# A change to a kernel

A Trainium2 kernel in Tile for eight cores. Each change is traced through the code before it is run; then its result is given, and at the end why.

## The inputs

From the reference program:

~~~python
kernel_name = 'mk_cond_resid_d1_seqx_r2_4806c4'
_drawn_inputs = setup_float32
def setup_float32(seed: int=0):
    np.random.seed(seed)
    _w = jnp.asarray
    def _rec_inputs():
        import jax
        import jax.numpy as jnp
        _rk = jax.random.key(0)
        x = 0.000341 + 1 * jax.random.normal(jax.random.fold_in(_rk, 1), (4, 1024, 512), jnp.float32)
        _lenS = 1024 - jax.random.randint(jax.random.fold_in(_rk, 7), (4,), 0, max(1, 1024 // 4) + 1, jnp.int32)
        _lenS2 = 1024 - jax.random.randint(jax.random.fold_in(_rk, 8), (4,), 0, max(1, 1024 // 4) + 1, jnp.int32)
        cond_512 = -0.003599 + 1.01223 * jax.random.normal(jax.random.fold_in(_rk, 11), (4, 256), jnp.float32)
        return (x, cond_512)
    x, cond_512 = _rec_inputs()
    def _L0_cond_setup():
        import jax, jax.numpy as jnp
        import numpy as np
        B, L, D = (8, 1024, 512)
        key = jax.random.key(0)
        k0, k1, k2, k3 = jax.random.split(key, 4)
        hidden0 = jax.random.normal(k0, (B, D // 2), dtype=jnp.float32)
        hidden1 = jax.random.normal(k1, (B, D // 2), dtype=jnp.float32)
        x = jax.random.normal(k2, (B, L, D), dtype=jnp.float32)
        W = jax.random.normal(k3, (3 * D, D), dtype=jnp.float32) * (1.0 / np.sqrt(3 * D))
        b = jnp.zeros((D,), dtype=jnp.float32)
        return {'hidden0': hidden0, 'hidden1': hidden1, 'x': x, 'W': W, 'b': b}
    _L0_cond_all = _L0_cond_setup()
    _L0_cond_in = {k: v for k, v in _L0_cond_all.items() if k in ('W', 'b')}
    del _L0_cond_all
    return {'x': x, 'cond_512': cond_512, 'L0_cond_W': _L0_cond_in['W'], 'L0_cond_b': _L0_cond_in['b']}
def setup_float32(seed=0):
    import zlib
    import numpy as np
    out = dict(_drawn_inputs(seed))
    spreads = {'L0_cond_b': (0.0, 0.1)}
    factors = {}
    for name, (base, spread) in spreads.items():
        noise = np.random.default_rng([zlib.crc32(name.encode()), seed]).standard_normal(out[name].shape)
        drawn = base * np.exp(spread * noise) if base else spread * noise
        out[name] = jnp.asarray(drawn.astype(out[name].dtype))
    for name, factor in factors.items():
        out[name] = (out[name] * factor).astype(out[name].dtype)
    return out
def setup_inputs():
    return {k: jnp.asarray(v).astype(jnp.bfloat16) for k, v in setup_float32(0).items()}
~~~

## The kernel

This version passes the check below.

~~~python
from concourse import bass, mybir
from concourse.libnrt import (
    PhysicalAddress,
    get_dma_mask_from_physical,
    logical_to_physical_core_id,
)
from concourse.masks import make_identity
BF = mybir.dt.bfloat16
F32 = mybir.dt.float32
ALU = mybir.AluOpType
AX = mybir.AxisListType
ET = mybir.EngineType
NB, L, D = 4, 1024, 512
H = D // 2
P = 128
R = 64
RC = 8
XG = [[0], [1], [2], [3]]
POOL_STORES = {(0, 0): (0, [0], 1), (1, 1): (1, [0], None)}
BYJ = [True, True, False, False]
JGROUPS = [[0], [1], [2, 3], [4, 5], [6, 7]]
TGROUPS = [[0], [1], [2, 3], [4, 5], [6, 7]]
PAIRS = [[0, 1], [4, 5], [2, 3], [6, 7]]
def input_shard_spec():
    return {
        "x": (None, ("core_a", "core_b"), None),
        "cond_512": (None, ("core_a", "core_b")),
        "L0_cond_W": (None, "hbm"),
        "L0_cond_b": ("hbm",),
    }
def _phys(arm, rank):
    return logical_to_physical_core_id(arm.logical - arm.logical % 8 + rank, arm.node_id_4)
def _mask(src, dst):
    return get_dma_mask_from_physical(src, dst)
def _popcount(m):
    return bin(m).count("1")
def kernel(tc, ins, outs):
    nc = tc.nc
    x, cond, W, b = ins["x"], ins["cond_512"], ins["L0_cond_W"], ins["L0_cond_b"]
    out = outs[0]
    nx = len(XG)
    slot_of = {}
    k = nx + 2
    for t in range(NB):
        for j in range(2) if BYJ[t] else [None]:
            for grp in JGROUPS if BYJ[t] else TGROUPS:
                if grp != [0]:
                    for r in grp:
                        slot_of[t, j, r] = k
                    k += 1
    nsems = k
    with (
        tc.tile_pool(name="const", bufs=1) as const,
        tc.tile_pool(name="work", bufs=1) as work,
        tc.tile_pool(name="psT", bufs=3, space=bass.MemoryType.PSUM) as psT,
        tc.tile_pool(name="psM", bufs=3, space=bass.MemoryType.PSUM) as psM,
        tc.tile_pool(name="psS", bufs=1, space=bass.MemoryType.PSUM) as psS,
        tc.manual_schedule(engines={ET.PE, ET.SP, ET.DVE, ET.Activation, ET.Pool}),
    ):
        xt = [const.tile([P, 2, D], BF, name=f"x{t}") for t in range(NB)]
        w2 = const.tile([P, 4, H], BF, name="w2")
        w1 = const.tile([P, 4, H], BF, name="w1")
        w3 = const.tile([P, H], BF, name="w3")
        c4 = const.tile([NB, 2, 64], BF, name="c4")
        cT = const.tile([P, NB], BF, name="cT")
        bcol = const.tile([P, 2], BF, name="bcol")
        ones = const.tile([P, RC], BF, name="ones")
        junk = const.tile([P, 512], BF, name="junk")
        ident_t = const.tile([P, P], BF, name="ident")
        ident = ident_t[:]
        F = [4 * len(gr) for gr in XG] + [2 * NB]
        PB = [const.tile([P, 4, 2, F[i]], BF if i < nx else F32, name=f"pb{i}") for i in range(nx + 1)]
        pay = [const.tile([P, F[i]], BF if i < nx else F32, name=f"pay{i}") for i in range(nx + 1)]
        O = [[const.tile([P, 2, 2, H], BF, name=f"o{t}_{g}") for g in range(4)] for t in range(NB)]
        def load_x(eng, t):
            eng.dma_start(out=xt[t][:], in_=x[t].rearrange("(p j) k -> p j k", j=2))
        nc.vector.memset(junk[:], 0.0)
        nc.vector.memset(ident, 0.0)
        nc.vector.memset(ones[:], 1.0 / L)
        def warm(n, k=512):
            for w in range(n):
                wps = psM.tile([P, 512], F32, name="ps")
                nc.tensor.matmul(wps[:, 0:k], lhsT=junk[:, 0:P], rhs=junk[:, 0:k], start=True, stop=True)
        def colsum_part(cs, i, js):
            (t,) = XG[i]
            for c in range(4):
                for j in js:
                    nc.tensor.matmul(cs[:, c, :], lhsT=xt[t][:, j, c::4], rhs=ones[:], start=(j == js[0]), stop=(j == js[-1]))
        cs0 = psS.tile([P, 4, RC], F32, name="cs")
        x0 = x[0].rearrange("(p j) k -> p j k", j=2)
        w1v = W[0:D, :].rearrange("(p c) n -> p c n", c=4)
        for arm in tc.SwitchCoreId([ET.SP, ET.PE, ET.Pool], n=128):
            h, g = arm.logical % 2, (arm.logical % 8) // 2
            nc.sync.dma_start(out=xt[0][:, h, :], in_=x0[:, h, :])
            nc.sync.dma_start(out=xt[0][:, 1 - h, :], in_=x0[:, 1 - h, :])
            nc.gpsimd.dma_start(out=w3[:], in_=W[2 * D : 3 * D, :].rearrange("(k g q) n -> g k q n", k=2, g=4)[g])
            nc.sync.dma_start(out=c4[:], in_=cond[:, :].unsqueeze(1).to_broadcast([NB, 2, 64]))
            nc.sync.dma_start(out=w2[:], in_=W[D : 2 * D, :].rearrange("(p c) n -> p c n", c=4))
            nc.sync.dma_start(out=bcol[:], in_=b[:].rearrange("(o p) -> p o", o=2), allow_slow_non_contiguous=True)
            nc.sync.dma_start(out=w1[:, 0:2, :], in_=w1v[:, 0:2, :])
            nc.sync.dma_start(out=w1[:, 2:4, :], in_=w1v[:, 2:4, :])
            warm(4)
            warm(1, 128)
            colsum_part(cs0, 0, [h])
        with tc.collective(
            replica_groups=[list(range(8))],
            shared_outs=[p[:] for p in PB] + [o[:, :, 1, :] if g == 0 else o[:] for oo in O for g, o in enumerate(oo)],
            sems=nsems,
        ) as cc:
            LS = cc.sems[nx + 1]
            make_identity(nc, ident, nomemset=True)
            pid_v = nc.vector.partition_id()
            hv = pid_v % 2
            hcol = hv * H
            xTs, pss, pbTs, pbSs, bTs, mts, late, css = {}, {}, {}, {}, {}, {}, {}, {}
            pcs = const.tile([P, 2, NB], F32, name="pcs")
            def colsum(i):
                if i == 0:
                    css[i] = cs0
                    return
                css[i] = psS.tile([P, 4, RC], F32, name="cs")
                colsum_part(css[i], i, [0] if i == 1 else [0, 1])
            def gate():
                nc.vector.memset(xt[1][0:1, 0, 0:1], 0.0)
                for arm in tc.SwitchCoreId([ET.SP], n=128):
                    for s in range(2):
                        j = s ^ (arm.logical % 2)
                        nc.sync.dma_start(out=xt[1][:, s, :], in_=x[1].rearrange("(p j) k -> p j k", j=2)[:, j, :])
                load_x(nc.sync, 2)
            def load_last():
                for arm in tc.SwitchCoreId([ET.SP], n=128):
                    if arm.logical % 8:
                        nc.sync.keepalive_nop([nc.sync.lower_ap(mts[0][:, 1, :])])
                    load_x(nc.sync, 3)
            def condT():
                tp = psT.tile([P, 4, P], BF, name="tp")
                nc.tensor.transpose(tp[:, 0, 0:NB], c4[:].rearrange("b o k -> b (o k)"), ident[0:NB, 0:NB])
                nc.scalar.copy(cT[:], tp[:, 0, 0:NB])
            def condpart():
                cs = psS.tile([P, 4, RC], F32, name="cs")[:, 0, 0 : 2 * NB]
                for oh in range(2):
                    o = cs[:, NB * oh : NB * (oh + 1)]
                    nc.tensor.matmul(o, lhsT=w3[:, oh * P : (oh + 1) * P], rhs=cT[:], start=True, stop=True)
                css[nx] = cs
            def payload(i):
                src = css[i] if i == nx else css[i][:, :, 0]
                if i in (1, 2, 3, nx):
                    nc.scalar.copy(pay[i][:], src)
                else:
                    nc.vector.tensor_copy(pay[i][:], src)
            def bcast(i):
                inc = cc.remote_dma_broadcast_einops(
                    PB[i][:].rearrange("p g h f -> p (g h) f"), pay[i][:], remote_sem=cc.sems[i], repeat="R p f -> S p R f", local_sem=LS
                )
                cc.wait_inc(cc.sems[i], inc, acquire=[PB[i][:]])
            def reduce_cond():
                nc.vector.tensor_reduce(
                    pcs[:].rearrange("p a b -> p (a b)"),
                    PB[nx][:, :, bass.ds(hv, 1), :].rearrange("p g h f -> p (h f) g"),
                    axis=AX.X,
                    op=ALU.add,
                )
            def bias_mm(i):
                gr = XG[i]
                n = len(gr)
                assert n == 1
                m = 8 if i < 2 else 4
                pbT = psS.tile([P, 2, m, R // m], F32, name="pbT")
                for oh in range(2):
                    for c in range(4):
                        part = PB[i][:, :, :, c].rearrange("p g h -> p (g h)") if i < 2 else PB[i][:, :, 0, c]
                        part = part.unsqueeze(2).to_broadcast([P, m, R // m])
                        nc.tensor.matmul(pbT[:, oh, :, :], lhsT=w2[:, c, oh * P : (oh + 1) * P], rhs=part, start=(c == 0), stop=False)
                    nc.tensor.matmul(pbT[:, oh, 0, 0:1], lhsT=ident, rhs=bcol[:, oh : oh + 1], start=False, stop=True)
                pbTs[i] = pbT
            def bias_red(i):
                pbT = pbTs[i]
                if i == 0:
                    reduce_cond()
                pbSs[i] = work.tile([P, 2], F32, name=f"pbS{i}")
                nc.vector.tensor_reduce(pbSs[i][:], pbT[:, :, :, 0], axis=AX.X, op=ALU.add)
            def bias_add(i):
                gr = XG[i]
                n = len(gr)
                pbS = pbSs[i]
                bT = work.tile([P, 2, n], BF, name=f"bT{i}")
                nc.vector.tensor_tensor(bT[:], pbS[:].unsqueeze(2), pcs[:, :, gr[0] : gr[0] + n], op=ALU.add)
                bTs[i] = bT
            def bias(i):
                bias_mm(i)
                bias_red(i)
                bias_add(i)
            def transp(t, j, cs=(0, 1, 2, 3)):
                if j == 0 and cs[0] == 0:
                    xTs[t] = work.tile([P, 4, 2, P], BF, name=f"xT{t}")
                tp = psT.tile([P, 4, P], BF, name="tp") if cs[0] == 0 else late[t, j]
                for c in cs:
                    nc.tensor.transpose(tp[:, c, :], xt[t][:, j, c::4], ident)
                late[t, j] = tp
            def unload(t, j):
                if (j == 0) != (t == 1):
                    nc.vector.tensor_copy(xTs[t][:, :, j, :], late[t, j][:])
                else:
                    nc.scalar.copy(xTs[t][:, :, j, :], late[t, j][:])
            def main(t, j, cs=(0, 1, 2, 3)):
                if (t, j) not in pss:
                    pss[t, j] = psM.tile([P, 512], F32, name="ps")
                ps = pss[t, j]
                for c in cs:
                    nc.tensor.matmul(ps[:, 0:H], lhsT=xTs[t][:, c, j, :], rhs=w1[:, c, :], start=(c == 0), stop=False)
            def finish(t, j):
                i = [k for k, gr in enumerate(XG) if t in gr][0]
                q = XG[i].index(t)
                if j == 0:
                    mts[t] = O[t][0][:, :, 0, :]
                ps = pss[t, j]
                for oh in range(2):
                    nc.tensor.matmul(
                        ps[:, oh * P : (oh + 1) * P], lhsT=bTs[i][:, oh, q : q + 1].to_broadcast([P, P]), rhs=ident, start=False, stop=(oh == 1)
                    )
            def emit(t, j):
                ps = pss[t, j]
                nc.vector.scalar_tensor_tensor(mts[t][:, j, :], ps[:, 0:H], 0.0, xt[t][:, j, bass.ds(hcol, H)], op0=ALU.max, op1=ALU.add)
            def store(arm, eng, t, grp, j):
                me = arm.pa.phys
                js = slice(0, 2) if j is None else slice(j, j + 1)
                g = grp[0] // 2
                if grp != [0]:
                    src = grp if grp[0] else grp[1:]
                    tot = sum(_popcount(_mask(_phys(arm, s), me)) for s in src)
                    h = slice(src[0] % 2, 2)
                    for jj in (0, 1) if j is None and BYJ[t] else (j,):
                        ja = js if jj is None or t == 1 else slice(jj, jj + 1)
                        cc.wait_inc(cc.sems[slot_of[t, jj, src[0]]], tot, acquire=[O[t][g][:, ja, h, :]])
                rows = out[t, g * 256 : (g + 1) * 256, :].rearrange("(p j) n -> p j n", j=2)[:, js, :]
                if grp == [0]:
                    eng.dma_start(out=rows[:, :, 0:H], in_=mts[t][:, js, :])
                elif len(grp) == 1:
                    h = grp[0] % 2
                    eng.dma_start(out=rows[:, :, h * H : (h + 1) * H], in_=O[t][g][:, js, h, :])
                else:
                    eng.dma_start(out=rows, in_=O[t][g][:, js].rearrange("p j h n -> p j (h n)"))
            def ship(t, part=None):
                js = slice(0, 2) if part is None else slice(part, part + 1)
                for arm in tc.SwitchCoreId([ET.Pool], n=128):
                    r = arm.logical % 8
                    if r == 0:
                        if (t, part) in POOL_STORES:
                            store(arm, nc.gpsimd, *POOL_STORES[t, part])
                        continue
                    flip = r % 2 if t == 1 else 0
                    dst = _phys(arm, 0)
                    pa = PhysicalAddress.from_phys(dst)
                    cc.remote_dma_fused(
                        [
                            bass.RemoteDMATransfer(
                                dma_engine_mask=_mask(arm.pa.phys, dst),
                                pieces=[
                                    (
                                        [bass.Src(mts[t][:, jj, :])],
                                        [bass.Dst(O[t][r // 2][:, jj ^ flip, r % 2, :], rid=pa.rid, pnc=pa.pnc, write_sem=cc.sems[slot_of[t, part, r]].sem)],
                                    )
                                    for jj in range(js.start, js.stop)
                                ],
                            )
                        ],
                        local_sem=LS,
                    )
            def pool_store(*a):
                for arm in tc.SwitchCoreId([ET.Pool], n=128):
                    if arm.logical % 8 == 0:
                        store(arm, nc.gpsimd, *a)
            def stores():
                order = [(0, [0], 0), (0, [1], 0), (0, [4, 5], 0), (0, [2, 3], 0)]
                order += [(0, [4, 5], 1), (0, [2, 3], 1), (0, [6, 7], None)]
                order += [(1, [1], None)] + [(1, grp, None) for grp in PAIRS[1:]]
                for t in range(2, NB):
                    order += [(t, grp, None) for grp in PAIRS]
                for arm in tc.SwitchCoreId([ET.Pool, ET.SP], n=128):
                    r = arm.logical % 8
                    me = arm.pa.phys
                    sent = (nx + 1) * nc.gpsimd.remote_dma_broadcast_local_sem_inc
                    if r == 0:
                        for k, (t, grp, j) in enumerate(order):
                            store(arm, nc.sync, t, grp, j)
                    else:
                        sent += sum(2 if bj else 1 for bj in BYJ) * _popcount(_mask(me, _phys(arm, 0)))
                    cc.wait_inc(LS, sent, acquire_for_writing=[p[:] for p in pay] + ([mts[u] for u in range(NB)] if r else []), block_collective=True)
            colsum(0)
            payload(0)
            gate()
            bcast(0)
            warm(1, 320)
            condT()
            transp(0, 0, (0, 1, 2))
            condpart()
            payload(nx)
            bcast(nx)
            transp(0, 0, (3,))
            unload(0, 0)
            transp(0, 1)
            unload(0, 1)
            bias_mm(0)
            main(0, 0, (0, 1))
            bias_red(0)
            bias_add(0)
            main(0, 0, (2, 3))
            finish(0, 0)
            emit(0, 0)
            colsum(1)
            payload(1)
            main(0, 1)
            finish(0, 1)
            emit(0, 1)
            load_last()
            bcast(1)
            ship(0, 0)
            ship(0, 1)
            transp(1, 0)
            unload(1, 0)
            transp(1, 1)
            unload(1, 1)
            bias_mm(1)
            colsum(2)
            payload(2)
            bcast(2)
            pool_store(0, [1], 1)
            bias_red(1)
            main(1, 0)
            bias_add(1)
            finish(1, 0)
            emit(1, 0)
            ship(1, 0)
            main(1, 1)
            finish(1, 1)
            emit(1, 1)
            ship(1, 1)
            transp(2, 0)
            unload(2, 0)
            transp(2, 1)
            unload(2, 1)
            bias_mm(2)
            bias_red(2)
            bias_add(2)
            main(2, 0)
            finish(2, 0)
            emit(2, 0)
            colsum(3)
            payload(3)
            bcast(3)
            main(2, 1)
            finish(2, 1)
            emit(2, 1)
            ship(2)
            transp(3, 0)
            unload(3, 0)
            transp(3, 1)
            unload(3, 1)
            bias(3)
            main(3, 0)
            finish(3, 0)
            emit(3, 0)
            main(3, 1)
            finish(3, 1)
            emit(3, 1)
            ship(3)
            stores()
            seen = [p[:] for p in PB] + [o[:] for oo in O for o in oo]
            nc.sync.keepalive_nop([nc.sync.lower_ap(ap) for ap in seen])
            nc.sync.clobber_nop([nc.sync.lower_ap(p[:]) for p in pay])
~~~

## The check

Each version is built for the chip and then run in the instruction-level simulator with its race detector on. The run must end, and the outputs must be finite and agree with the reference within bounds. A version can fail by a data race, a semaphore race, a deadlock, NaN or inf, wrong values, a read of memory that it has not written, or a refusal by the build. The simulator fills memory that was never written with NaN and refuses most reads of bytes that still belong to an earlier tile. Tile gives a tile its slot at its first write; tiles of one tag take their slots in the order in which the code first writes them, while other ready work may be reordered; a deadlock over slots is found when the kernel is built.

## Change 1, to the kernel above

~~~diff
--- before.py
+++ after.py
@@ -230,8 +230,10 @@
                     tot = sum(_popcount(_mask(_phys(arm, s), me)) for s in src)
                     h = slice(src[0] % 2, 2)
                     for jj in (0, 1) if j is None and BYJ[t] else (j,):
-                        ja = js if jj is None or t == 1 else slice(jj, jj + 1)
-                        cc.wait_inc(cc.sems[slot_of[t, jj, src[0]]], tot, acquire=[O[t][g][:, ja, h, :]])
+                        if not BYJ[t] and jj == 1:
+                            continue
+                        ja = slice(0, 2) if not BYJ[t] or t == 1 else slice(jj, jj + 1)
+                        cc.wait_inc(cc.sems[slot_of[t, jj if BYJ[t] else None, src[0]]], tot, acquire=[O[t][g][:, ja, h, :]])
                 rows = out[t, g * 256 : (g + 1) * 256, :].rearrange("(p j) n -> p j n", j=2)[:, js, :]
                 if grp == [0]:
                     eng.dma_start(out=rows[:, :, 0:H], in_=mts[t][:, js, :])
@@ -274,8 +276,8 @@
                 order = [(0, [0], 0), (0, [1], 0), (0, [4, 5], 0), (0, [2, 3], 0)]
                 order += [(0, [4, 5], 1), (0, [2, 3], 1), (0, [6, 7], None)]
                 order += [(1, [1], None)] + [(1, grp, None) for grp in PAIRS[1:]]
-                for t in range(2, NB):
-                    order += [(t, grp, None) for grp in PAIRS]
+                order += [(2, [0, 1], 0), (2, [0, 1], 1)] + [(2, grp, None) for grp in PAIRS[1:]]
+                order += [(3, [0, 1], 0), (3, [0, 1], 1)] + [(3, grp, None) for grp in PAIRS[1:]]
                 for arm in tc.SwitchCoreId([ET.Pool, ET.SP], n=128):
                     r = arm.logical % 8
                     me = arm.pa.phys
~~~

### Trace

1. The diff by hunk.
 - Hunk 1, in `store`: the wait loop skips `jj == 1` when `BYJ[t]` is false. `ja` becomes `slice(0, 2)` for every `t` with `BYJ` false and for `t == 1`. The semaphore key uses `None` in place of `jj` when `BYJ` is false. It touches the acquired range of `O[t][g]` and the choice in `cc.sems`.
 - Hunk 2, in `stores`: for t = 2 and 3 the entry `(t, [0, 1], None)` becomes two entries, with j = 0 and j = 1. The other pairs stay at `None`. It touches `O[2][0]`, `O[3][0]` and rows 0 to 255 of `out[2]` and `out[3]`. No pool tag or tile is added.

2. Semaphore keys. With `nx = 4`, `k` starts at 6. For t = 0 and 1, each j takes groups [1], [2,3], [4,5], [6,7]: t=0 has 6 to 9 and 10 to 13, t=1 has 14 to 17 and 18 to 21. For t=2, keys `(2, None, 1)`, `(2, None, 2)` and `(2, None, 3)` and onward hold slots 22 to 25; t=3 holds 26 to 29. Does the new lookup find its key? For `(2, [0,1], 0)`, `grp[0]` is 0, so `src = grp[1:] = [1]`; the key is `slot_of[2, None, 1]`, slot 22. It exists. For `(2, [4,5], None)` the loop is `(None,)`, `None == 1` is false, and the key is `slot_of[2, None, 4]`, slot 24, as before. No KeyError arises.

3. Old paths through the changed loop. For t=0 with j=0, `BYJ` is true, so there is no skip; `ja = slice(0,1)` and the key is `slot_of[0, 0, 4]`. For `(0, [6,7], None)`, jj runs over 0, 1 and each acquires its own slice. For t=1 with `None`, both waits take `slice(0, 2)`; the old `js` was also `slice(0, 2)`, and no t=1 entry that waits has an integer j. `POOL_STORES[1, 1]` is `(1, [0], None)`, which bypasses the wait block. These paths are unchanged.

4. Can a wait be made twice, asking for a count that never comes? `ship(2)` on rank 1 issues one `remote_dma_fused` with two pieces and `write_sem=cc.sems[slot_of[2, None, 1]]`, and the passing code waits `tot = popcount(mask(rank 1, rank 0))` once for it. Trip j=0 makes that wait once. Trip j=1 has the loop `(1,)`, and `if not BYJ[t] and jj == 1: continue` drops it. The total per slot stays one wait of `tot`, so the deadlock suspicion closes on that `continue`.

5. Does the j=1 store read remote bytes without a wait? It reads `O[2][0][:, 1:2]`, both halves. Half 1 is written by rank 1, pieces `jj = 0, 1`, with `flip = 0`. The one semaphore counts the whole fused transfer, and the Trainium skill's DMA page says only the full increment means all data landed. The j=0 trip waits for that full count and acquires `O[2][0][:, 0:2, 1:2, :]`, which includes row j=1. Both entries are issued by `nc.sync` in adjacent list positions inside the same `r == 0` arm, so the SP sequencer passes the wait before it issues the second DMA. Had `ja` been `slice(0, 1)`, row 1 would lack an acquire; `ja = slice(0, 2) if not BYJ[t]` closes this.

6. Local half. `mts[2]` is `O[2][0][:, :, 0, :]`; `emit(2, 0)` and `emit(2, 1)` write rows 0 and 1 by VectorE. Both are written in program order before `stores()`, and Tile draws the read-after-write edges for each slice. The j=1 store depends on `emit(2, 1)`. For t=3 the same holds with `emit(3, 1)`, slot 26.

7. Coverage and shapes. For j=0, `rows` is `[128, 1, 512]` at even rows of 0 to 255; for j=1, odd rows. The source `O[t][g][:, js]` rearranged to `p j (h n)` is `[128, 1, 512]`, bf16 on both sides, contiguous runs of 1024 B. Together the two stores write what the one store wrote, each element once. The two DMAs are not ordered with each other, but they touch disjoint bytes in `out` and only read `O`. The issuing engine is SP, dtype equal, so no cast is asked of HWDGE.

8. Progress and the tail. Ranks other than 0 issue nothing new. SP on rank 0 meets the waits in the same sequence as before: 22, 24, 23, 25, then 26, 28, 27, 29. `sent` counts only remote traffic, so `LS` is unaffected by two more local stores. The final `keepalive_nop` over `o[:]` names both new readers' tile, and their completion semaphores are Tile's.

9. Weighing. No count, key, slice or byte range changed without its match. The riskiest new access is the j=1 read of `O[2][0][:, 1:2, 1, :]` with no wait of its own; the preceding SP wait on slot 22, with its acquire over `slice(0, 2)`, closes it. The forecast is that the version passes.

Verdict before the run: it passes the check (chance of passing: 95 in 100).

### Result

The version passed the check.

## Why change 1 passed

A near version deadlocked:

~~~text
concourse.bass_interp.DeadlockException: Deadlock detected!
 Core 0 deadlocked waiting for Sem97 (barrier_Pool_Activation_PE_DVE_SP_release), sem=0 is_ge 1 in instruction I-13227
 Core 0 deadlocked waiting for Sem96 (barrier_Pool_Activation_PE_DVE_SP_gather), sem=3 is_ge 4 in instruction I-13235
~~~

From that version to this one:

~~~diff
--- before.py
+++ after.py
@@ -231,5 +231,7 @@
                     h = slice(src[0] % 2, 2)
                     for jj in (0, 1) if j is None and BYJ[t] else (j,):
-                        ja = js if jj is None or t == 1 else slice(jj, jj + 1)
+                        if not BYJ[t] and jj == 1:
+                            continue
+                        ja = slice(0, 2) if not BYJ[t] or t == 1 else slice(jj, jj + 1)
                         cc.wait_inc(cc.sems[slot_of[t, jj if BYJ[t] else None, src[0]]], tot, acquire=[O[t][g][:, ja, h, :]])
                 rows = out[t, g * 256 : (g + 1) * 256, :].rearrange("(p j) n -> p j n", j=2)[:, js, :]
~~~

The place most open to breakage is the count announced on rank 1's slot for t=2 and t=3. `ship(2)` and `ship(3)` each issue one fused transfer with a single slot, so `tot` arrives once, while `stores` now visits `(t, [0, 1], 0)` and `(t, [0, 1], 1)`. Both visits look up `slot_of[t, None, 1]` (22 and 26). `if not BYJ[t] and jj == 1: continue` drops the second announcement, and `ja = slice(0, 2) if not BYJ[t] ...` makes the one announcement cover both rows, so the j=1 store's read also depends on it.

The rule, from the tools' settled behaviour, is that `cc.wait_inc` on a slot of `cc.sems`, without `block_collective=True`, executes nothing itself: it declares a further gain, and later accesses to the acquired buffer, and the kernel's end, wait for it. The near version lacks the skip, so slots 22 and 26 are each promised `tot` twice; its `slice(jj, jj + 1)` ties the second promise to row 1. The j=1 store then needs 2·`tot`, which never comes. In the message, core 0's barrier has `sem=3 is_ge 4`: one engine never arrives, likely SP, held at that store; the message does not name it.

Without the skip but with the wide range, the second promise would still be made, so the j=1 store would again wait for 2·`tot`, as would the kernel's end (not run). What the chip does is not run.

The trace in hindsight. The forecast was right. Step 4 decided it: one `tot` per slot, kept by the `continue`. It treats `wait_inc` as an executed wait, "Trip j=0 makes that wait once", and step 5 says "the SP sequencer passes the wait before it issues the second DMA"; in truth the call only declares, and the stores that touch the acquired range wait. Step 9's "with no wait of its own" holds in that the j=1 trip declares nothing; the acquire over `slice(0, 2)` makes the j=1 read a dependent itself, and its "preceding SP wait" is the j=0 store's wait, not one that the call executes. Slots 22 to 29 and the 1024 B runs recount correctly. The pass settles, for the simulator, the doubts on keys, row coverage and progress.

To carry over. When a store fed by one remote transfer is split in two, check that the transfer's semaphore gain is still declared exactly once and that this declaration's `acquire` covers the bytes both stores read.
